# A change to a kernel

A Trainium2 kernel in raw Bass. Each change is traced through the code before it is run; then its result is given, and at the end why.

## The kernel

This version passes the check below. Parts that the changes do not touch are left out, as marked.

~~~python
from contextlib import ExitStack
import concourse.bass as bass
from concourse import mybir
F32 = mybir.dt.float32
BF16 = mybir.dt.bfloat16
I32 = mybir.dt.int32
U32 = mybir.dt.uint32
ALU = mybir.AluOpType
ACT = mybir.ActivationFunctionType
AX = mybir.AxisListType.X
P = 128
TPG = 4
GROUP = P * TPG
TOP = 128
# ... lines 15 to 18 left out
ROOT = float(P) ** -0.5
# ... lines 20 to 23 left out
class Plan:
    def __init__(self, nodes, edges):
        self.N, self.E = nodes, edges
        self.DS, self.ES, self.AS = 2, 2, 2
        groups = (edges + GROUP - 1) // GROUP
        self.EG = groups
        self.E_ROUNDS = (groups + self.ES - 1) // self.ES
        self.A_ROUNDS = (groups + self.AS - 1) // self.AS
        self.AG = self.EG + 1
        self.EP = self.AG * GROUP
        self.ET = self.AG * TPG
        self.NF = nodes // GROUP
        self.DG = ceil_to((nodes + GROUP - 1) // GROUP, self.DS)
        self.R = self.DG * GROUP
        self.D_ROUNDS = self.DG // self.DS
        self.FOUND = groups * TPG
        self.EARLY, self.MIDDLE = 176, 8
# ... lines 41 to 46 stand in the diff
        assert self.NG <= P and self.FOUND <= 2 * self.DG and (nodes - self.NF * GROUP) % TPG == 0
def tiles(ap):
    return ap.rearrange("p (t f) -> p t f", t=TPG)
def over(ap, n):
    return ap.unsqueeze(2).to_broadcast([ap.shape[0], ap.shape[1], n])
def each(ap, n):
    return ap.unsqueeze(1).to_broadcast([ap.shape[0], n, ap.shape[1]])
# ... lines 54 to 58 left out
class Flow:
    def __init__(self, groups, slots, period, at, step, tail=1):
        self.groups, self.slots, self.period, self.step = groups, slots, period, step
        self.rounds = in_slot(groups, slots, 0)
        self.order = sorted((time % period, k, int(time // period)) for k, time in enumerate(at))
        behind = max(late for _, _, late in self.order)
        self.first = -(-behind // slots) + 1
        self.looped = max(self.first, self.rounds - tail)
# ... lines 67 to 76 left out
    def head(self):
        return self.rounds_of(range(min(self.first, self.rounds)))
    def loop(self, eng):
        if self.looped > self.first:
            with eng.Fori(self.first, self.looped) as i:
                for _, k, slot, j in self.one_round(i):
                    self.step(k, slot, j)
    def rest(self):
        return self.rounds_of(range(self.looped, self.rounds + self.first - 1))
# ... lines 86 to 116 left out
    def sb(self, name, shape, dt=F32):
        return self.nc.alloc_sbuf_tensor(name, shape, dt)
# ... lines 119 to 124 left out
class Norm:
    def __init__(self, mem, name, S, per, squares=True, stats=False, by_scalar=False):
        self.per, self.mem = per, mem
# ... lines 128 to 206 left out
    def scale_moments(self, dve, i, s, j, out, y):
        self.wait_for_root(dve, i, s, j)
        for t in range(TPG):
            c = slice(t * P, (t + 1) * P)
            ins = dve.tensor_scalar(out[:, c], y[:, c], self.mv[s][:, t, 0:1], self.rstd[s][:, t:t + 1],
                                    ALU.subtract, ALU.mult)
# ... lines 213 to 230 left out
class Weights:
    def __init__(self, nc):
        mem = Mem(nc)
# ... lines 234 to 264 left out
        self.own = mem.sb("w_own", [P, 3, P])
# ... lines 266 to 283 left out
def fold_weights(nc, A, W, bank):
    mem = Mem(nc)
# ... lines 286 to 297 left out
    loaded, made, step = mem.sem("f_loaded"), mem.sem("f_pool_made"), mem.sem("f_vector_step")
# ... lines 299 to 318 left out
    def gpsimd(pool):
# ... lines 320 to 322 left out
        pool.memset(W.heads[:], float(depth) ** -0.5).then_inc(made, 1)
# ... lines 324 to 327 left out
        pool.affine_select(out=W.ident[:], in_=W.ident[:], compare_op=ALU.is_equal, fill=0.0,
                           base=0, pattern=[[1, P]], channel_multiplier=-1).then_inc(made, 1)
        pool.affine_select(out=heads, in_=heads, compare_op=ALU.is_ge, fill=0.0, base=0,
                           pattern=[[-depth, HEADS], [0, depth]], channel_multiplier=1).then_inc(made, 1)
        pool.wait_ge(made, 7)
        pool.affine_select(out=heads, in_=heads, compare_op=ALU.is_ge, fill=0.0, base=depth - 1,
                           pattern=[[depth, HEADS], [0, depth]], channel_multiplier=-1).then_inc(made, 1)
    def vector(dve):
        steps = [0]
        def then(ins):
            ins.then_inc(step, 1)
            steps[0] += 1
            dve.wait_ge(step, steps[0])
# ... lines 341 to 347 left out
        def split(out, x, member):
            n, m = x.shape
            high, middle, low, sum_ = (part3[k][0:n, 0:m] for k in range(4))
            then(dve.tensor_copy(high, x))
            then(dve.tensor_tensor(x, x, high, ALU.subtract))
            then(dve.tensor_copy(middle, x))
            then(dve.tensor_tensor(x, x, middle, ALU.subtract))
            then(dve.tensor_copy(low, x))
            then(dve.tensor_scalar(sum_, high, member[0], None, ALU.mult))
            then(dve.scalar_tensor_tensor(sum_, middle, member[1], sum_, ALU.mult, ALU.add))
            then(dve.scalar_tensor_tensor(sum_, low, member[2], sum_, ALU.mult, ALU.add))
# ... lines 359 to 383 left out
        for k in range(3):
# ... lines 385 to 389 left out
            then(dve.tensor_copy(W.own[:, k, :], bank[2][:, 0:P]))
# ... lines 391 to 398 left out
        then(dve.tensor_tensor(W.own[:, 0, :], W.own[:, 0, :], W.pna_dense[:], ALU.add))
# ... lines 400 to 455 left out
class EdgeData:
    def __init__(self, nc, plan):
        mem = Mem(nc)
        self.src0 = mem.sb("e_src0", [P, plan.LT], I32)
        self.src = mem.sb("e_src", [P, plan.LT], I32)
        self.coef = mem.sb("e_coef", [P, plan.LT])
        self.dst0 = mem.sb("e_dst0", [P, plan.ET], I32)
        self.src_first = mem.sb("e_src_first", [P, plan.LT], I32)
        self.out = mem.sb("e_out", [P, plan.ET], I32)
        self.out_first = mem.sb("e_out_first", [P, plan.ET], I32)
        self.last = mem.sb("e_last", [P, plan.ET])
        self.dinv = mem.sb("e_dinv", [P, plan.ET])
        self.amp = mem.sb("e_amp", [P, plan.ET])
        self.att = mem.sb("e_att", [P, plan.ET])
class OwnRows:
    def __init__(self, nc, plan):
        mem = Mem(nc)
        self.own = mem.sb("o_own", [P, plan.ET, 3])
        self.moved = mem.sem("o_moved")
# ... lines 475 to 481 stand in the diff
def scan_rows(nc, A, D, W, plan, ready, turned, back, tokens):
    EG = plan.AG
    mem = Mem(nc)
    dst, prev = mem.sb("r_dst", [EG, GROUP], I32), mem.sb("r_prev", [EG, GROUP], I32)
    wt = mem.sb("r_wt", [EG, GROUP])
    keep, low = mem.sb("r_keep", [EG, GROUP], BF16), mem.sb("r_low", [EG, GROUP], BF16)
    ones, zeros = mem.sb("r_ones", [EG, GROUP]), mem.sb("r_zeros", [EG, GROUP])
    whole = mem.sb("r_whole", [EG, GROUP])
# ... lines 490 to 494 left out
    loaded, step, stored = mem.sem("r_loaded"), mem.sem("r_vector_step"), mem.sem("r_stored")
# ... lines 496 to 501 left out
    def sync_store(sp):
        sp.wait_ge(full, 1)
        sp.dma_start(D["keep"], keep[:]).then_inc(stored, 16)
        sp.dma_start(D["low"], low[:]).then_inc(stored, 16)
        sp.dma_start(D["rcount"], inv[:]).then_inc(stored, 16)
        sp.wait_ge(stored, 48)
# ... lines 508 to 510 left out
    def vector(dve):
        steps = [0]
        def then(ins):
            ins.then_inc(step, 1)
            steps[0] += 1
            dve.wait_ge(step, steps[0])
        dve.wait_ge(begun, 3)
        dve.wait_ge(loaded, 48)
        then(dve.tensor_tensor(keep[:], dst[:], prev[:], ALU.is_equal))
        then(dve.tensor_scalar(low[:], keep[:], -1.0, -LOW, ALU.add, ALU.mult))
        then(dve.tensor_tensor_scan(part[0][:], keep[:], ones[:], 0.0, ALU.mult, ALU.add))
        then(dve.tensor_tensor_scan(part[1][:], keep[:], wt[:], 0.0, ALU.mult, ALU.add))
        dve.tensor_tensor_scan(whole[:], keep[:], zeros[:], 1.0, ALU.mult, ALU.add).then_inc(ends, 1)
# ... lines 524 to 535 left out
    def tensor_lines(pe):
        ready(pe)
        pe.wait_ge(ends, 1)
        last = slice(GROUP - 1, GROUP)
        for k, rows in enumerate((part[0], part[1], whole)):
            mm = pe.transpose(turned[0:1, k * P:k * P + EG], rows[:, last], W.ident[0:EG, 0:EG])
# ... lines 542 to 554 left out
    def counts(dve):
        dve.wait_ge(turned_counts, 1)
        return [tokens[:, k * TPG * EG:(k + 1) * TPG * EG].rearrange("p (t g) -> p g t", t=TPG) for k in range(2)]
    return dict(sync=sync, sync_store=sync_store, vector_begin=vector_begin, vector=vector, vector_last=vector_last,
                tensor_lines=tensor_lines, tensor_back=tensor_back, tensor_counts=tensor_counts, counts=counts)
def edge_tables(nc, A, D, W, Ed, Own, plan, counts):
    C, ET, EG = plan.C, plan.ET, plan.AG
    mem = Mem(nc)
    nxt, prev = mem.sb("t_next", [P, ET], I32), mem.sb("t_prev", [P, ET], I32)
# ... lines 564 to 569 stand in the diff
    base = mem.sb("t_base", [P, C, 3])
# ... lines 571 to 577 stand in the diff
        for out, src in ((dsti[:], "dst_tok"), (nxt[:], "next_tok"), (prev[:], "prev_tok"), (Ed.coef[:, 0:ET], "w_tok"), (Ed.src0[:, 0:ET], "src_tok"),
                         (Ed.dst0[:], "dst0_tok")):
# ... lines 580 to 592 stand in the diff
            steps[0] += 1
            dve.wait_ge(step, steps[0])
        flat = lambda ap: ap.rearrange("p (g t) -> p g t", t=TPG)
# ... lines 596 to 607 stand in the diff
        then(dve.tensor_tensor(square[:], Ed.dinv[:], Ed.dinv[:], ALU.mult))
        then(dve.scalar_tensor_tensor(square[:], square[:], -0.5, deg[:], ALU.mult, ALU.mult))
        then(dve.scalar_tensor_tensor(Ed.dinv[:], square[:], 1.5, Ed.dinv[:], ALU.add, ALU.mult))
        dve.tensor_copy(Own.own[:, :, 1], Ed.dinv[:]).then_inc(tabled, 1)
    def vector_first(dve):
        def then(ins):
            ins.then_inc(step, 1)
# ... lines 615 to 622 stand in the diff
        dve.reciprocal(Ed.att[:], Ed.amp[:])
    def scalar_root(act):
        act.wait_ge(degs, 1)
        act.activation(Ed.dinv[:], deg[:], ACT.Sqrt).then_inc(rooted, 1)
    def scalar(act):
        act.wait_ge(tabled, 1)
        act.activation(Ed.amp[:], cnt[:], ACT.Ln, bias=1.0).then_inc(logged, 1)
    def gpsimd(pool):
# ... lines 631 to 636 stand in the diff
    def done(eng):
        eng.wait_ge(tabled, 1)
        eng.wait_ge(stored, 16)
    return dict(sync=sync, sync_base=sync_base, vector_begin=vector_begin, vector=vector, vector_first=vector_first,
                vector_scalers=vector_scalers, scalar_root=scalar_root, scalar=scalar, gpsimd=gpsimd, done=done)
def scores(nc, A, W, plan, score):
    N, Q = plan.N, plan.Q
    mem = Mem(nc)
# ... lines 645 to 660 left out
    def load(act, j):
        whole = [g for g in members[j] if g < plan.NF]
# ... lines 663 to 665 left out
        for q, g in enumerate(members[j]):
            if g >= plan.NF:
                parts = (N - g * GROUP) // TPG
# ... lines 669 to 706 left out
    for q in range(4):
# ... lines 708 to 710 left out
        if q * Q <= plan.NF < (q + 1) * Q and plan.NF < plan.NG:
            last = slice(0, N - plan.NF * GROUP)
            pieces = [p for p in pieces if p[0] != 32 * q] + [(32 * q, count + 1, last)]
            if count:
                pieces.append((32 * q, count, slice(last.stop, GROUP)))
    def move(act):
        act.wait_ge(cleared, 1)
        act.wait_ge(scored, Q)
        for first, count, cols in pieces:
            act.copy(score[first:first + count, cols], bank_score[first:first + count, cols]).then_inc(moved, 1)
# ... lines 721 to 723 left out
def top_nodes(nc, A, D, W, plan, score, scored, weight, bank):
    LEVELS, LISTS = 2, 8
    mem = Mem(nc)
    ROWS = (32, LISTS)
    v1, i1, n1 = mem.sb("k_v1", [P, TOP]), mem.sb("k_i1", [P, TOP], U32), mem.sb("k_n1", [P, TOP])
    n1i = mem.sb("k_n1i", [P, TOP], I32)
    basei, basef = mem.sb("k_basei", [P, 1 + LEVELS], I32), mem.sb("k_basef", [P, 1 + LEVELS])
# ... lines 731 to 734 left out
    fmi = [mem.sb(f"k_fmi{r}", [r, TOP], I32) for r in ROWS]
    placei, countingi = mem.sb("k_placei", [P, LISTS], I32), mem.sb("k_countingi", [P, TOP], I32)
# ... lines 737 to 740 left out
    before, after, rank = mem.sb("k_before", [P, LISTS]), mem.sb("k_after", [P, LISTS]), mem.sb("k_rank", [P, LISTS])
    member = mem.sb("k_member", [P, LISTS, TOP])
    ids = mem.sb("k_ids", [P, 2 + LEVELS], I32)
# ... lines 744 to 752 left out
    step, loaded, made = mem.sem("k_step"), mem.sem("k_loaded"), mem.sem("k_made")
# ... lines 754 to 777 left out
    def gpsimd(pool):
        pool.iota(basei[:], [[0, 1 + LEVELS]], base=0, channel_multiplier=GROUP).then_inc(made, 1)
        pool.wait_ge(made, 1)
        for n, r in enumerate(ROWS):
            pool.iota(basei[0:r, n + 1:n + 2], [[0, 1]], base=0, channel_multiplier=merged[n].shape[1]).then_inc(made, 1)
        pool.iota(placei[:], [[TOP, LISTS]], base=0, channel_multiplier=1).then_inc(made, 1)
        pool.iota(countingi[:], [[1, TOP]], base=0, channel_multiplier=0).then_inc(made, 1)
    def gpsimd_find(pool):
# ... lines 786 to 789 left out
        for k in range(LEVELS + 1):
            pool.indirect_dma_start(out=ids[:, k + 1:k + 2], out_offset=None, in_=D[f"top_id{LEVELS - k}"],
                                    in_offset=bass.IndirectOffsetOnAxis(ap=ids[:, k:k + 1], axis=0)).then_inc(found, 16)
            pool.wait_ge(found, 16 * (k + 1))
        pool.indirect_dma_start(out=xt[:], out_offset=None, in_=A["x"],
                                in_offset=bass.IndirectOffsetOnAxis(ap=ids[:, LEVELS + 1:], axis=0)).then_inc(found, 16)
# ... lines 796 to 834 left out
    def vector(dve):
        steps = [0]
        def then(ins):
            ins.then_inc(step, 1)
            steps[0] += 1
            dve.wait_ge(step, steps[0])
        def best(values, out, place):
            last = TOP // 8 - 1
            for r in range(TOP // 8):
                c = slice(8 * r, 8 * r + 8)
                then(dve.max(out[:, c], values[:]))
                if r == last:
                    dve.sem_inc(value_found, 1)
                then(dve.max_index(place[:, c], out[:, c], values[:]))
                if r < last:
                    then(dve.match_replace(values[:], out[:, c], values[:], LOW))
        def numbered(out, place, number, base):
            then(dve.tensor_copy(number[:], place[:]))
            then(dve.tensor_scalar(number[:], number[:], base, None, ALU.add))
# ... lines 854 to 909 left out
        then(dve.tensor_tensor(weight[:], w0[:], nn[:], ALU.subtract))
# ... lines 911 to 923 left out
def prelude(nc, A, D, W, Ed, Own, plan):
    Q = plan.Q
    mem = Mem(nc)
# ... lines 927 to 930 left out
    tables = edge_tables(nc, A, D, W, Ed, Own, plan, rows["counts"])
    marks = scores(nc, A, W, plan, score)
    top = top_nodes(nc, A, D, W, plan, score, marks["done"], weight, bank)
    with nc.Block() as block:
        @block.sync
        def _(sp):
            marks["sync"](sp)
            rows["sync"](sp)
            tables["sync"](sp)
            tables["sync_base"](sp)
# ... lines 941 to 945 left out
        def _(pool):
            tables["gpsimd"](pool)
            fold["gpsimd"](pool)
            top["gpsimd"](pool)
            tables["done"](pool)
# ... lines 951 to 957 left out
        def _(dve):
            marks["vector"](dve)
            rows["vector_begin"](dve)
            tables["vector_begin"](dve)
            marks["vector_window"](dve)
            rows["vector"](dve)
            tables["vector"](dve)
            rows["vector_last"](dve)
            tables["vector_first"](dve)
            fold["vector"](dve)
            top["vector"](dve)
            tables["vector_scalers"](dve)
        @block.scalar
        def _(act):
            marks["begin"](act)
            for j in range(Q):
                if j == 5:
                    tables["scalar_root"](act)
                marks["copy"](act, j)
            marks["move"](act)
            tables["scalar"](act)
# ... lines 979 to 994 left out
def dense_pass(nc, A, D, W, Ed, Own, Rows, banks, plan):
    S, N, DG, rounds = 2, plan.N, plan.DG, plan.D_ROUNDS
    mem = Mem(nc)
    sb = lambda n: [mem.sb(f"d_{n}{s}", [P, GROUP]) for s in range(S)]
# ... lines 999 to 1001 left out
    nT, h, y3, x3, x3T, h3, x4 = (sb(name) for name in ("nT", "h", "y3", "x3", "x3T", "h3", "x4"))
# ... lines 1003 to 1005 left out
    first = Norm(mem, "dn", S, 3)
    inner = Norm(mem, "di", S, 1)
    last = Norm(Mem(nc), "dl", S, 1, squares=False, stats=True)
# ... lines 1009 to 1027 left out
    def parts_of(g):
        return (N - g * GROUP) // TPG if isinstance(g, int) and g >= plan.NF else P
    def part(ap, g, width=P):
        return bass.AP(tensor=ap.tensor, offset=g * GROUP * width, ap=[[TPG * width, parts_of(g)], [1, TPG * width]])
    def sync(sp):
        t1, t2, t3 = (groups_of(D[f"x{k}"]) for k in (1, 2, 3))
        def step(k, s, i):
# ... lines 1035 to 1041 left out
            if k == LOAD_MORE:
# ... lines 1043 to 1045 left out
                sp.dma_start(more[s][0:parts_of(g), :], part(D["node_row"], g, MORE)).then_inc(more_loaded[s], 16)
# ... lines 1047 to 1050 left out
            if k == ST1:
                wait(sp, first.normed[s], first.nth(i, 0))
                sp.dma_start(t1[g], x1[s][:]).then_inc(st1[s], 16)
            if k == ST2:
                wait(sp, first.normed[s], first.nth(i, 1))
                sp.dma_start(t2[g], x2[s][:]).then_inc(st2[s], 16)
            if k == ST3:
                wait(sp, last.normed[s], i + 1)
                sp.dma_start(t3[g], x3[s][:]).then_inc(st3[s], 16)
            if k == ST4:
                wait(sp, final.normed[s], i + 1)
                sp.dma_start(part(D["out"], g), x4[s][0:parts_of(g), :]).then_inc(st4[s], 16)
        return Flow(DG, S, PERIOD, AT, step, tail=2)
    def stored(eng):
# ... lines 1065 to 1071 left out
    def pairs_read(eng):
        for s in range(S):
            eng.wait_ge(first.normed[s], first.per * rounds)
# ... lines 1075 to 1097 left out
    def y3_read(eng):
        for s in range(S):
            eng.wait_ge(last.normed[s], rounds)
# ... lines 1101 to 1103 left out
    def tensor(pe):
        def step(k, s, i):
            if k == TURN:
                wait(pe, loaded[s], 16 * i + 16)
                wait(pe, first.normed[s], first.per * i)
# ... lines 1109 to 1117 left out
            if k == N_TURN:
                wait(pe, first.normed[s], first.nth(i, 2))
# ... lines 1120 to 1131 left out
            if k == TURN3:
                wait(pe, last.normed[s], i + 1)
# ... lines 1134 to 1145 left out
    def scalar(act):
        def step(k, s, i):
# ... lines 1148 to 1150 left out
            if k == SQUARE0:
                wait(act, layers_made[s], i + 1)
                first.square(act, i, s, 0, both[s][:, :, 0, :])
            if k == SQUARE1:
                wait(act, combined[s], i + 1)
                first.square(act, i, s, 1, both[s][:, :, 1, :])
            if k == SCALE1:
                wait(act, st2[s], 16 * i)
                wait(act, added[s], i)
                wait(act, first.rooted[s], first.nth(i, 1))
                for t in range(TPG):
                    ins = act.activation(x2[s][:, t * P:(t + 1) * P], both[s][:, t, 1, :], ACT.Copy,
                                         scale=first.rstd[s][:, t:t + 1])
                ins.then_inc(first.normed[s], 1)
            if k == SQUARE2:
                wait(act, biased[s], i + 1)
                first.square(act, i, s, 2, both[s][:, :, 0, :])
# ... lines 1168 to 1179 left out
            if k == LAST:
                wait(act, st3[s], 16 * i)
                wait(act, x3_turned[s], i)
                last.scale_moments_by_scalar(act, i, s, 0, x3[s], y3[s])
# ... lines 1184 to 1192 left out
            if k == SCALE4:
                wait(act, st4[s], 16 * i)
                final.scale_by_scalar(act, i, s, 0, x4[s], bank_msg[s])
        return Flow(DG, S, PERIOD, AT, step)
    def gpsimd(pool):
        if plan.ET > plan.FOUND:
            pool.memset(Ed.src[:, plan.FOUND:plan.ET], 0)
            pool.memset(Ed.src_first[:, plan.FOUND:plan.ET], 0)
# ... lines 1201 to 1208 left out
        def step(k, s, i):
            if k in (FIND0, FIND1):
                find()
            for j, sum_ in enumerate((SUM0, SUM1, SUM2)):
                if k == (ROOT0, ROOT1, ROOT2)[j]:
                    first.root(pool, i, s, j, W.minus_half)
            if k == ADD:
                wait(pool, first.normed[s], first.nth(i, 1))
# ... lines 1217 to 1231 left out
        return Flow(DG, S, PERIOD, AT, step, tail=rounds)
    def vector(dve):
# ... lines 1234 to 1236 left out
        def step(k, s, i):
# ... lines 1238 to 1248 left out
            if k == BIAS:
                wait(dve, first.normed[s], first.nth(i, 1))
# ... lines 1251 to 1263 left out
            if k == JOIN:
                wait(dve, added[s], i + 1)
                wait(dve, inner.normed[s], i + 1)
                wait(dve, last.normed[s], i)
# ... lines 1268 to 1285 left out
class Gather:
# ... lines 1287 to 1289 left out
    def tile(self, pool, s, t, g):
        pool.indirect_dma_start(
            out=self.rows[s][:, t * P:(t + 1) * P], out_offset=None, in_=self.table,
            in_offset=bass.IndirectOffsetOnAxis(ap=self.index[:, g * TPG + t:g * TPG + t + 1], axis=0),
# ... lines 1294 to 1298 left out
def pos(ap, g):
    return ap[:, bass.ds(g * GROUP, GROUP)]
class EdgeRows:
    def __init__(self, nc, A, D, Ed, plan):
        mem = Mem(nc)
        self.A, self.D, self.Ed, self.count = A, D, Ed, plan.FOUND
        self.src = [mem.sb(f"g_src{s}", [P, TPG, WIDE]) for s in range(plan.ES)]
        self.own = mem.sb("g_own", [P, plan.EG * GROUP])
        self.src_landed, self.own_landed = mem.sems("g_src_landed", plan.ES), mem.sem("g_own_landed")
    def fetch_src(self, pool, g, t):
        s, at = g % len(self.src), g * TPG + t
        pool.indirect_dma_start(
            out=self.src[s][:, t, :], out_offset=None, in_=self.D["wide"],
            in_offset=bass.IndirectOffsetOnAxis(ap=self.Ed.src0[:, at:at + 1], axis=0),
# ... lines 1313 to 1315 left out
    def fetch_own(self, pool, at):
        pool.indirect_dma_start(
            out=self.own[:, at * P:(at + 1) * P], out_offset=None, in_=self.A["x"],
            in_offset=bass.IndirectOffsetOnAxis(ap=self.Ed.dst0[:, at:at + 1], axis=0),
# ... lines 1320 to 1322 left out
def gcn_edges(nc, A, D, W, Ed, Rows, dense, banks, plan):
    S, rounds = plan.ES, plan.E_ROUNDS
    mem = Mem(nc)
    rows = lambda n: [mem.sb(f"g_{n}{s}", [P, GROUP]) for s in range(S)]
    src = Rows.src
    u, y, x1, x1T, post, ownd, run, scaled = (dense[n] for n in ("h", "x1", "xT", "n", "x2", "nT", "x2b", "y3"))
    keep = [mem.sb(f"g_keep{s}", [P, GROUP], BF16) for s in range(S)]
# ... lines 1330 to 1333 left out
    last = Norm(Mem(nc), "gl", S, 1, squares=False, stats=True)
    (taken, weighed, own_weighed, src_turned, own_turned, masked, scanned, summed, made, mixed, x1_turned, x1_copied, post_made,
     amped, both, posted, stored, post_stored) = (mem.sems("g_" + n, S) for n in (
# ... lines 1337 to 1341 left out
    before = lambda i, s: i + 1 if s else i
    column = lambda ap, i, s, t: ap[:, bass.ds((i * S + s) * TPG + t, 1)]
    own = lambda i, s, t: Rows.own[:, bass.ds((i * S + s) * GROUP + t * P, P)]
# ... lines 1345 to 1367 left out
        return Flow(plan.EG, S, PERIOD, AT, step, tail=rounds)
    def scalar(act):
        def step(k, s, i):
# ... lines 1371 to 1387 left out
            if k == LAST:
                if opens(i, s):
                    dense["xT_read"](act)
                wait(act, stored[s], 16 * i)
# ... lines 1392 to 1408 left out
    def vector(dve):
        def step(k, s, i):
# ... lines 1411 to 1427 left out
            if k == OUTER:
# ... lines 1429 to 1431 left out
                wait(dve, last.normed[s], i)
# ... lines 1433 to 1452 left out
    def tensor(pe):
        def step(k, s, i):
# ... lines 1455 to 1470 left out
            if k == TURN1:
                wait(pe, last.normed[s], i + 1)
# ... lines 1473 to 1486 left out
    def sync(sp):
        def step(k, s, i):
            g = i * S + s
            if k == LOAD_KEEP:
                wait(sp, scanned[s], i)
                mem.settle(sp)
                sp.dma_start(keep[s][:], D["keep"][bass.ds(g, 1), :].to_broadcast([P, GROUP])).then_inc(masked[s], 16)
            if k == STORE:
                wait(sp, last.normed[s], i + 1)
                mem.settle(sp)
                sp.dma_start(table[g + plan.DG], x1[s][:]).then_inc(stored[s], 16)
# ... lines 1498 to 1502 left out
    def all_stored(eng):
        for s in range(S):
            eng.wait_ge(stored[s], 16 * in_slot(plan.EG, S, s))
            eng.wait_ge(post_stored[s], 16 * in_slot(plan.EG, S, s))
    return dict(sync=sync, tensor=tensor, scalar=scalar, gpsimd=gpsimd, vector=vector, stored=all_stored)
def node_and_first_edge_layer(nc, A, D, W, Ed, Own, plan):
    GAP = 59
    banks = [nc.alloc_psum_tensor(f"n_banks{k}", [P, 4 * GROUP], F32) for k in range(2)]
    Rows = EdgeRows(nc, A, D, Ed, plan)
    dense = dense_pass(nc, A, D, W, Ed, Own, Rows, banks, plan)
    edges = gcn_edges(nc, A, D, W, Ed, Rows, dense, banks, plan)
    with nc.Block() as block:
        @block.sync
        def _(sp):
            overlapped(sp, dense["sync"](sp), edges["sync"](sp), GAP)
            dense["stored"](sp)
            edges["stored"](sp)
        @block.tensor
        def _(pe):
            overlapped(pe, dense["tensor"](pe), edges["tensor"](pe), GAP)
        @block.scalar
        def _(act):
            overlapped(act, dense["scalar"](act), edges["scalar"](act), GAP)
        @block.gpsimd
        def _(pool):
            overlapped(pool, dense["gpsimd"](pool), edges["gpsimd"](pool), GAP)
        @block.vector
        def _(dve):
            overlapped(dve, dense["vector"](dve), edges["vector"](dve), GAP)
def pna_edges(nc, A, D, W, Ed, plan):
    S, rounds = plan.ES, plan.E_ROUNDS
    mem = Mem(nc)
# ... lines 1535 to 1539 left out
    low, keep = ([mem.sb(f"p_{n}{s}", [P, GROUP], BF16) for s in range(S)] for n in ("low", "keep"))
# ... lines 1541 to 1546 left out
    (turned, copied, made, negated, squared, maxed, minned, summed, square_summed, averaged, spread, m2_made, varied, clamped,
     rooted, tile_made, begun, amped, mixed, powered, counted, post_loaded, stored) = (mem.sems("p_" + n, S) for n in (
        "turned", "copied", "made", "negated", "squared", "maxed", "minned", "summed", "square_summed", "averaged", "spread",
        "m2_made", "varied", "clamped", "rooted", "tile_made", "begun", "amped", "mixed", "powered", "counted", "post_loaded",
        "stored"))
# ... lines 1552 to 1554 left out
    before = lambda i, s: i + 1 if s else i
# ... lines 1556 to 1564 left out
    with nc.Block() as block:
        @block.sync
        def _(sp):
            def step(k, s, i):
# ... lines 1569 to 1572 left out
                if k == LOAD_LOW:
# ... lines 1574 to 1576 left out
                    sp.dma_start(low[s][:], D["low"][bass.ds(i * S + s, 1), :].to_broadcast([P, GROUP])).then_inc(low_loaded[s], 16)
                if k == LOAD_KEEP:
# ... lines 1579 to 1581 left out
                    sp.dma_start(keep[s][:], D["keep"][bass.ds(i * S + s, 1), :].to_broadcast([P, GROUP])).then_inc(keep_loaded[s], 16)
# ... lines 1583 to 1587 left out
                if k == STORE:
                    wait(sp, norm.normed[s], i + 1)
                    mem.settle(sp)
                    sp.dma_start(tout[i * S + s + plan.DG], x2[s][:]).then_inc(stored[s], 16)
            pipelined(sp, plan.EG, S, PERIOD, AT, step)
            for s in range(S):
                sp.wait_ge(stored[s], 16 * in_slot(plan.EG, S, s))
        @block.gpsimd
        def _(pool):
            def step(k, s, i):
# ... lines 1598 to 1601 left out
                if k == POWER:
# ... lines 1603 to 1606 left out
                    pool.tensor_tensor(norm.rstd[s][:], norm.rstd[s][:], Ed.last[:, bass.ds((i * S + s) * TPG, TPG)],
# ... lines 1608 to 1638 left out
        def _(act):
            def step(k, s, i):
# ... lines 1641 to 1662 left out
                if k == SCALE:
                    wait(act, stored[s], 16 * i)
# ... lines 1665 to 1667 left out
        def _(dve):
# ... lines 1669 to 1672 left out
            end = slice(GROUP - 1, GROUP)
            def step(k, s, i):
                if k == SCAN_MAX:
# ... lines 1676 to 1679 left out
                    dve.tensor_tensor_scan(mx[s][:], low[s][:], bank_src[:], mx[s - 1][:, end], ALU.add, ALU.max).then_inc(maxed[s], 1)
                if k == SCAN_SUM:
# ... lines 1682 to 1684 left out
                    dve.tensor_tensor_scan(s1[s][:], keep[s][:], bank_src[:], s1[s - 1][:, end], ALU.mult, ALU.add).then_inc(summed[s], 1)
                if k == SCAN_MIN:
# ... lines 1687 to 1690 left out
                    dve.tensor_tensor_scan(mn[s][:], low[s][:], neg[s][:], mn[s - 1][:, end], ALU.add, ALU.max).then_inc(minned[s], 1)
                if k == SCAN_SQUARE:
# ... lines 1693 to 1695 left out
                    dve.tensor_tensor_scan(s2[s][:], keep[s][:], sqr[s][:], s2[s - 1][:, end], ALU.mult, ALU.add).then_inc(square_summed[s], 1)
# ... lines 1697 to 1706 left out
                if k == SUBTRACT:
                    wait(dve, spread[s], i + 1)
                    wait(dve, m2_made[s], i + 1)
                    dve.tensor_tensor(var[s][:], var[s][:], m2[s][:], ALU.subtract).then_inc(varied[s], 1)
# ... lines 1711 to 1713 left out
                if k in (MIX_A, MIX_B):
# ... lines 1715 to 1722 left out
                    for scale, n, first, done in ((Ed.amp, 1, begun, amped), (Ed.att, 2, amped, mixed)):
                        wait(dve, first[s], 2 * i + half + 1)
# ... lines 1725 to 1731 left out
def attention_edges(nc, A, D, W, Ed, plan):
    S, rounds = plan.AS, plan.A_ROUNDS
    mem = Mem(nc)
    rows = lambda n, cols=GROUP, dt=F32: [mem.sb(f"a_{n}{s}", [P, cols], dt) for s in range(S)]
    src, own, srcT, ownT, q, qk, gap, prob, pv, den, acc, o = (rows(n) for n in (
        "src", "own", "srcT", "ownT", "q", "qk", "gap", "prob", "pv", "den", "acc", "o"))
    yT, n, nT, h, n2, x2bT, y3, x3, broad = (rows(name) for name in ("yT", "n", "nT", "h", "n2", "x2bT", "y3", "x3", "broad"))
    peak, inv = rows("peak", GROUP + 1), rows("inv", TPG * HEADS)
    low, keep = rows("low", GROUP, BF16), rows("keep", GROUP, BF16)
    typ = [mem.sb(f"a_typ{s}", [3 * TYPES, GROUP], I32) for s in range(S)]
    hot = [mem.sb(f"a_hot{s}", [3 * TYPES, GROUP], BF16) for s in range(S)]
    bank_src, bank_own, bank_v, bank_fade, bank_y, bank_x = (mem.ps("a_b" + n) for n in ("src", "own", "v", "fade", "y", "x"))
    bank_ff = [mem.ps(f"a_bff{s}") for s in range(S)]
    outer, inner = Norm(mem, "an", S, 1), Norm(mem, "ai", S, 1)
    last = Norm(Mem(nc), "al", S, 1, squares=False, stats=True)
    gsrc = Gather(mem, "as", S, Ed.src, D["x2"], src)
    (own_loaded, types_loaded, low_loaded, keep_loaded, src_turned, src_copied, own_turned, own_spread, q_made, q_moved, k_made,
     matched, hot_made, logits, peaked, carried, differed, split, exped, v_made, weighed, prob_summed, values_summed, sum_turned,
     inverted, widened, spread, divided, out_made, residual, y_made, n_turned, n_copied, hidden, gelued, ff_made, evicted, ff_turned,
     biased, x_turned, joined, stored) = (mem.sems("a_" + name, S) for name in (
# ... lines 1752 to 1754 left out
        "n_turned", "n_copied", "hidden", "gelued", "ff_made", "evicted", "ff_turned", "biased", "x_turned", "joined", "stored"))
    began = mem.sem("a_began")
    tin, tout = groups_of(D["x2"]), groups_of(D["x3"])
    keep_row = D["keep"].rearrange("g f -> (g f)").unsqueeze(0)
# ... lines 1759 to 1761 left out
    before = lambda i, s: i + 1 if s else i
# ... lines 1763 to 1773 left out
    with nc.Block() as block:
        @block.sync
        def _(sp):
            def step(k, s, i):
                g = group(i, s)
                if k == LOAD_OWN:
                    wait(sp, own_turned[s], i)
                    mem.settle(sp)
                    sp.dma_start(own[s][:], tin[g + plan.DG]).then_inc(own_loaded[s], 16)
# ... lines 1783 to 1786 left out
                if k == LOAD_LOW:
                    wait(sp, peaked[s], i)
                    mem.settle(sp)
                    sp.dma_start(low[s][:], D["low"][bass.ds(g, 1), :].to_broadcast([P, GROUP])).then_inc(low_loaded[s], 16)
                if k == LOAD_KEEP:
                    wait(sp, own_spread[s], i)
                    mem.settle(sp)
                    sp.dma_start(keep[s][:], keep_row[:, bass.ds(g * GROUP + 1, GROUP)].to_broadcast([P, GROUP])).then_inc(keep_loaded[s], 16)
                if k == STORE:
                    wait(sp, last.normed[s], i + 1)
                    mem.settle(sp)
                    sp.dma_start(tout[g + plan.DG], x3[s][:]).then_inc(stored[s], 16)
            pipelined(sp, plan.EG, S, PERIOD, AT, step)
            for s in range(S):
                sp.wait_ge(stored[s], 16 * in_slot(plan.EG, S, s))
        @block.gpsimd
        def _(pool):
            pool.wait_ge(began, 2 * S + 4)
            def step(k, s, i):
# ... lines 1806 to 1821 left out
                if k == LAST_ROOT:
                    last.root(pool, i, s, 0, W.minus_half)
            pipelined(pool, plan.EG, S, PERIOD, AT, step, tail=rounds)
        @block.tensor
        def _(pe):
            def step(k, s, i):
# ... lines 1828 to 1831 left out
                if k == TURN_OWN:
                    wait(pe, own_loaded[s], 16 * i + 16)
                    wait(pe, q_moved[s - 1], before(i, s))
                    transpose_tiles(pe, bank_own, own[s], W.ident).then_inc(own_turned[s], 1)
# ... lines 1836 to 1885 left out
        def _(act):
            def step(k, s, i):
# ... lines 1888 to 1936 left out
                if k == LAST:
                    wait(act, stored[s], 16 * i)
                    last.scale_moments_by_scalar(act, i, s, 0, x3[s], y3[s])
            pipelined(act, plan.EG, S, PERIOD, AT, step)
        @block.vector
        def _(dve):
# ... lines 1943 to 1948 left out
            def step(k, s, i):
                if k == SPREAD_OWN:
# ... lines 1951 to 1956 left out
                    dve.tensor_tensor_scan(backward(ownT[s]), backward(keep[s]), backward(bank_own), ownT[s - 1][:, 0:1],
# ... lines 1958 to 1963 left out
                if k == PEAK:
# ... lines 1965 to 1969 left out
                    dve.tensor_tensor_scan(backward(peak[s][:, 0:GROUP]), backward(bank_fade), backward(low[s]), peak[s - 1][:, 0:1],
                                           ALU.max, ALU.add).then_inc(peaked[s], 1)
                if k == DIFFER:
# ... lines 1973 to 1975 left out
                    dve.tensor_tensor(gap[s][:], peak[s][:, 1:], bank_fade[:], ALU.subtract).then_inc(differed[s], 1)
# ... lines 1977 to 2021 left out
                if k == JOIN:
                    wait(dve, inner.normed[s], i + 1)
                    wait(dve, x_turned[s], i + 1)
                    wait(dve, last.normed[s], i)
                    dve.tensor_tensor(y3[s][:], n2[s][:], bank_x[:], ALU.add).then_inc(joined[s], 1)
                if k == MOMENTS:
                    wait(dve, joined[s], i + 1)
                    last.moments(dve, i, s, y3[s])
                if k == SHIFT:
                    last.shift_moments(dve, i, s, 0)
            pipelined(dve, plan.EG, S, PERIOD, AT, step)
def message_edges(nc, A, D, W, Ed, plan):
    S, rounds = plan.ES, plan.E_ROUNDS
    mem = Mem(nc)
    rows = lambda n: [mem.sb(f"m_{n}{s}", [P, GROUP]) for s in range(S)]
    src, own, srcT, ownT, mx, h, y, x4 = (rows(n) for n in ("src", "own", "srcT", "ownT", "mx", "h", "y", "x4"))
    wrow = [mem.sb(f"m_wrow{s}", [1, GROUP]) for s in range(S)]
    low = [mem.sb(f"m_low{s}", [P, GROUP], BF16) for s in range(S)]
# ... lines 2040 to 2043 left out
    (src_turned, src_copied, made, scanned, own_turned, own_copied, own_made, hidden, relued, out_made, residual, own_loaded,
     row_loaded, stored) = (mem.sems("m_" + n, S) for n in (
        "src_turned", "src_copied", "made", "scanned", "own_turned", "own_copied", "own_made", "hidden", "relued", "out_made",
        "residual", "own_loaded", "row_loaded", "stored"))
    began = mem.sem("m_began")
    tin = groups_of(D["x3"])
    low_row = D["low"].rearrange("g f -> (g f)").unsqueeze(0)
    group = lambda i, s: plan.EG - 1 - s - i * S
    before = lambda i, s: i + 1 if s else i
# ... lines 2053 to 2059 left out
    with nc.Block() as block:
        @block.sync
        def _(sp):
            def step(k, s, i):
                g = group(i, s)
                if k == LOAD_OWN:
# ... lines 2066 to 2068 left out
                    sp.dma_start(own[s][:], tin[g + plan.DG]).then_inc(own_loaded[s], 16)
                if k == LOAD_ROWS:
# ... lines 2071 to 2074 left out
                    sp.dma_start(low[s][:], low_row[:, bass.ds(g * GROUP + 1, GROUP)].to_broadcast([P, GROUP])).then_inc(row_loaded[s], 16)
            pipelined(sp, plan.EG, S, PERIOD, AT, step)
        @block.gpsimd
        def _(pool):
            def step(k, s, i):
                if k == FETCH0:
                    wait(pool, src_turned[s], i)
                if k in FETCH:
                    gsrc.tile(pool, s, FETCH.index(k), group(i, s))
                if k == SCATTER0:
                    wait(pool, norm.normed[s], i + 1)
                if k in SCATTER:
                    t = SCATTER.index(k)
# ... lines 2088 to 2094 stand in the diff
                pool.wait_ge(stored[s], in_slot(plan.EG, S, s) * 16 * TPG)
        @block.tensor
        def _(pe):
            def step(k, s, i):
                if k == TURN_SRC:
                    gsrc.arrived(pe, i, s)
                    wait(pe, scanned[s - 1], before(i, s))
                    transpose_tiles(pe, bank_src, src[s], W.ident).then_inc(src_turned[s], 1)
# ... lines 2103 to 2107 left out
                if k == TURN_OWN:
                    wait(pe, own_loaded[s], 16 * i + 16)
                    wait(pe, own_copied[s - 1], before(i, s))
                    transpose_tiles(pe, bank_own, own[s], W.ident).then_inc(own_turned[s], 1)
# ... lines 2112 to 2125 left out
        def _(act):
            def step(k, s, i):
# ... lines 2128 to 2144 left out
                if k == SCALE:
                    wait(act, norm.inverted[s], 4 * i + 4)
                    wait(act, stored[s], i * 16 * TPG)
                    norm.scale_by_scalar(act, i, s, 0, x4[s], y[s])
            pipelined(act, plan.EG, S, PERIOD, AT, step)
        @block.vector
        def _(dve):
# ... lines 2152 to 2154 left out
            def step(k, s, i):
                if k == SCAN:
# ... lines 2157 to 2160 left out
                    dve.tensor_tensor_scan(backward(mx[s]), backward(low[s]), backward(bank_src), mx[s - 1][:, 0:1],
                                           ALU.add, ALU.max).then_inc(scanned[s], 1)
                if k == RESIDUAL:
# ... lines 2164 to 2166 left out
                    dve.tensor_tensor(y[s][:], bank_out[s][:], own[s][:], ALU.add).then_inc(residual[s], 1)
                if k == SUM:
                    norm.sums(dve, i, s, 0)
                if k == NEWTON:
                    norm.wait_for_root(dve, i, s, 0)
            pipelined(dve, plan.EG, S, PERIOD, AT, step)
def build(nc, A, out, nodes, edges):
    plan = Plan(nodes, edges)
    EG, AG, R = plan.EG, plan.AG, plan.R
    D = {"out": out}
# ... lines 2177 to 2183 stand in the diff
        (f"top_id{n}", (r * TOP, 1), I32) for n, r in enumerate((P, 32, 8))
    ):
        D[n] = nc.dram_tensor("scratch_" + n, shape, dt, kind="Internal").ap()
    W = Weights(nc)
    Ed = EdgeData(nc, plan)
    Own = OwnRows(nc, plan)
    with nc.cleanup_on_exit():
# ... lines 2191 to 2198 left out
def laid_out(inputs):
    import numpy as np
    a = {k: np.asarray(v) for k, v in inputs.items()}
    nodes, edges = a["x"].shape[0], a["src"].shape[0]
    plan = Plan(nodes, edges)
    def by_row(v, fill, shift=0):
        flat = np.full(plan.EP + 2, fill, v.dtype)
        flat[1:edges + 1] = v
        if shift < 0:
            flat[0] = -1
        return np.ascontiguousarray(flat[1 + shift:1 + shift + plan.EP].reshape(plan.AG, GROUP))
    def by_tile(v):
        return np.ascontiguousarray(v.reshape(plan.AG, P, TPG).transpose(1, 0, 2).reshape(P, plan.ET))
# ... lines 2212 to 2214 left out
    out = {
        "x": a["x"], "x_wide": np.concatenate([a["x"], np.zeros((nodes, MORE), np.float32)], axis=1),
        "dst_row": by_row(a["dst"], nodes), "prev_row": by_row(a["dst"], nodes, -1), "w_row": by_row(a["edge_weight"], 0),
        "type_row": by_row(a["edge_type_8"], 0),
        "dst_tok": by_tile(by_row(a["dst"], nodes)), "next_tok": by_tile(by_row(a["dst"], nodes, 1)),
        "prev_tok": by_tile(by_row(a["dst"], nodes, -1)),
# ... lines 2221 to 2239 left out
    return out, nodes, edges
def kernel(**inputs):
    import numpy as np
    import concourse.bacc as bacc
    from concourse.bass_utils import run_bass_kernel_spmd
    arrays, nodes, edges = laid_out(inputs)
    nc = bacc.Bacc("TRN2", target_bir_lowering=False, num_devices=1)
    A, fed = {}, {}
# ... lines 2248 to 2254 stand in the diff
~~~

## The check

Each version is built for the chip and then run in the instruction-level simulator with its race detector on. The run must end, and the outputs must be finite and agree with the reference within bounds. A version can fail by a data race, a semaphore race, a deadlock, NaN or inf, wrong values, a read of memory that it has not written, or a refusal by the build. The simulator fills memory that was never written with NaN and refuses most reads of bytes that still belong to an earlier tile.

## Change 1, to the kernel above

~~~diff
--- before.py
+++ after.py
@@ -41,6 +41,7 @@
         self.REST = self.FOUND - self.EARLY - self.MIDDLE
         self.LT = self.ET
         self.C = (nodes + P - 1) // P
+        self.SPARE = P
         self.NG = ceil_to(nodes, GROUP) // GROUP
         self.Q = min(32, self.NG)
         assert self.EP > edges and self.AG <= P
@@ -475,7 +476,7 @@
     def scatter(self, pool, D, Ed, plan, t):
         pool.indirect_dma_start(
             out=D["node_row"], out_offset=bass.IndirectOffsetOnAxis(ap=Ed.out[:, t:t + 1], axis=0),
-            in_=self.own[:, t, :], in_offset=None, bounds_check=plan.N - 1, oob_is_err=False,
+            in_=self.own[:, t, :], in_offset=None,
         ).then_inc(self.moved, 16)
     def settled(self, eng, plan):
         eng.wait_ge(self.moved, 16 * plan.FOUND)
@@ -564,6 +565,7 @@
     dsti = mem.sb("t_dst", [P, ET], I32)
     cnt, end = mem.sb("t_cnt", [P, ET]), mem.sb("t_end", [P, ET])
     first = mem.sb("t_first", [P, ET])
+    spare_i, spare = mem.sb("t_spare_i", [P, 1], I32), mem.sb("t_spare", [P, 1])
     deg, square = mem.sb("t_deg", [P, ET]), mem.sb("t_square", [P, ET])
     pos = mem.sb("t_pos", [P, ET], I32)
     base_i = mem.sb("t_base_i", [P, C], I32)
@@ -571,7 +573,6 @@
     loaded, step, stored = mem.sem("t_loaded"), mem.sem("t_vector_step"), mem.sem("t_stored")
     made, logged, tables = mem.sem("t_pool_made"), mem.sem("t_logged"), mem.sem("t_tables")
     degs, rooted, tabled = mem.sem("t_degs"), mem.sem("t_rooted"), mem.sem("t_tabled")
-    NONE = float(1 << 22)
     LOADS = 6
     steps = [0]
     def sync(sp):
@@ -580,13 +581,14 @@
             sp.dma_start(out, A[src]).then_inc(loaded, 16)
     def sync_base(sp):
         sp.wait_ge(tables, 3)
-        sp.dma_start(D["node_row"].rearrange("(p c) k -> p c k", p=P), base[:]).then_inc(stored, 16)
+        sp.dma_start(D["node_row"][0:P * C, :].rearrange("(p c) k -> p c k", p=P), base[:]).then_inc(stored, 16)
     def vector_begin(dve):
-        dve.wait_ge(made, 2)
+        dve.wait_ge(made, 3)
         dve.tensor_copy(base[:, :, 0], base_i[:]).then_inc(tables, 1)
         dve.memset(base[:, :, 1], 1.0).then_inc(tables, 1)
         dve.tensor_copy(base[:, :, 2], base_i[:]).then_inc(tables, 1)
         dve.tensor_copy(Own.own[:, :, 0], pos[:]).then_inc(tables, 1)
+        dve.tensor_copy(spare[:], spare_i[:]).then_inc(tables, 1)
     def vector(dve):
         def then(ins):
             ins.then_inc(step, 1)
@@ -596,12 +598,13 @@
         count, weight = counts(dve)
         dve.tensor_scalar(flat(deg[:]), weight, 1.0, None, ALU.add).then_inc(degs, 1)
         then(dve.tensor_copy(flat(cnt[:]), count))
-        dve.wait_ge(tables, 4)
+        dve.wait_ge(tables, 5)
         then(dve.scalar_tensor_tensor(Own.own[:, :, 2], Own.own[:, :, 0], 1.0, cnt[:], ALU.add, ALU.subtract))
         dve.wait_ge(loaded, 16 * LOADS)
         then(dve.tensor_tensor(Ed.last[:], dsti[:], nxt[:], ALU.not_equal))
-        then(dve.tensor_scalar(end[:], Ed.last[:], -NONE, NONE, ALU.mult, ALU.add))
-        then(dve.tensor_tensor(end[:], end[:], dsti[:], ALU.add))
+        then(dve.tensor_scalar(end[:], dsti[:], spare[:, 0:1], None, ALU.subtract))
+        then(dve.tensor_tensor(end[:], end[:], Ed.last[:], ALU.mult))
+        then(dve.tensor_scalar(end[:], end[:], spare[:, 0:1], None, ALU.add))
         then(dve.tensor_copy(Ed.out[:], end[:]))
         dve.wait_ge(rooted, 1)
         then(dve.reciprocal(Ed.dinv[:], Ed.dinv[:]))
@@ -615,8 +618,8 @@
             steps[0] += 1
             dve.wait_ge(step, steps[0])
         then(dve.tensor_tensor(first[:], dsti[:], prev[:], ALU.not_equal))
-        then(dve.tensor_scalar(first[:], first[:], -NONE, NONE, ALU.mult, ALU.add))
-        then(dve.tensor_tensor(first[:], first[:], dsti[:], ALU.add))
+        then(dve.scalar_tensor_tensor(first[:], dsti[:], spare[:, 0:1], first[:], ALU.subtract, ALU.mult))
+        then(dve.tensor_scalar(first[:], first[:], spare[:, 0:1], None, ALU.add))
         then(dve.tensor_copy(Ed.out_first[:], first[:]))
     def vector_scalers(dve):
         dve.wait_ge(logged, 1)
@@ -631,6 +634,7 @@
         pool.iota(pos[:].rearrange("p (g t) -> p g t", t=TPG), [[GROUP, EG], [1, TPG]], base=plan.R,
                   channel_multiplier=TPG).then_inc(made, 1)
         pool.iota(base_i[:], [[1, C]], base=0, channel_multiplier=C).then_inc(made, 1)
+        pool.iota(spare_i[:], [[0, 1]], base=plan.N, channel_multiplier=1).then_inc(made, 1)
         if plan.LT > ET:
             pool.memset(Ed.src0[:, ET:], 0)
             pool.memset(Ed.coef[:, ET:], 0.0)
@@ -2088,7 +2092,7 @@
                     at = group(i, s) * TPG + t
                     pool.indirect_dma_start(
                         out=D["out"], out_offset=bass.IndirectOffsetOnAxis(ap=Ed.out_first[:, at:at + 1], axis=0),
-                        in_=x4[s][:, t * P:(t + 1) * P], in_offset=None, bounds_check=plan.N - 1, oob_is_err=False,
+                        in_=x4[s][:, t * P:(t + 1) * P], in_offset=None,
                     ).then_inc(stored[s], 16)
             pipelined(pool, plan.EG, S, PERIOD, AT, step, tail=rounds)
             for s in range(S):
@@ -2177,7 +2181,7 @@
     for k in (1, 2, 3):
         D[f"x{k}"] = nc.dram_tensor(f"table_x{k}", (R + EG * GROUP, P), F32, kind="Internal").ap()
     for n, shape, dt in (
-        ("node_row", (P * plan.C, 3), F32), ("keep", (AG, GROUP), BF16), ("low", (AG, GROUP), BF16),
+        ("node_row", (P * plan.C + plan.SPARE, 3), F32), ("keep", (AG, GROUP), BF16), ("low", (AG, GROUP), BF16),
         ("rcount", (AG, GROUP), F32),
         ("post", (EG * GROUP, P), F32), ("wide", (nodes, WIDE), F32),
     ) + tuple((f"top_val{n}", (r * TOP, 1), F32) for n, r in enumerate((P, 32))) + tuple(
@@ -2248,7 +2252,7 @@
     for name, v in arrays.items():
         fed["in_" + name] = v
         A[name] = nc.dram_tensor("in_" + name, v.shape, mybir.dt.from_np(v.dtype), kind="ExternalInput").ap()
-    out = nc.dram_tensor("out_rows", (nodes, P), F32, kind="ExternalOutput").ap()
+    out = nc.dram_tensor("out_rows", (nodes + P, P), F32, kind="ExternalOutput").ap()
     build(nc, A, out, nodes, edges)
     r = run_bass_kernel_spmd(nc, [fed], core_ids=[0])
-    return r.results[0]["out_rows"]
+    return r.results[0]["out_rows"][0:nodes]
~~~

### Trace

1. The diff, hunk by hunk.
   - Plan gains `SPARE = P`, which is 128.
   - `OwnRows.scatter` into `D["node_row"]` loses `bounds_check` and `oob_is_err`.
   - `edge_tables` gains SBUF `t_spare_i` [P,1] I32 and `t_spare` [P,1] F32, and `NONE` goes.
   - `sync_base` writes rows 0 to P*C-1 of a longer `node_row`. `vector_begin` waits `made` 3 and does a fifth `tables` increment.
   - `vector` waits `tables` 5 and builds `end`, hence `Ed.out`, by subtract, multiply, add.
   - `vector_first` builds `first`, hence `Ed.out_first`, in two operations.
   - Pool adds an iota for `spare_i`.
   - The message scatter into `D["out"]` loses its bounds check. `node_row` gets P*C+128 rows, `out_rows` gets nodes+128, and the result is sliced to `[0:nodes]`.

2. Who writes the new operands? `pool.iota(spare_i[:], [[0, 1]], base=plan.N, channel_multiplier=1).then_inc(made, 1)` gives partition p the value N+p. It is the third `made` increment in `tables["gpsimd"]`, and the vector wait of 3 needs all three, in whatever order they land. `made` here is `t_pool_made`; the fold's and the top's have other names. The read of `spare_i` is covered.

3. `tables` counts base 0, memset, base 2, Own position, spare: 1 to 5, all from VectorE, which the Trainium skill gives as strict FIFO. `sync_base` waits 3, so it sees the three parts of `base`. `vector` waits 5, so `spare[:]` has been written before it becomes a pointer scalar. That also covers the stale same-engine scalar read of which the skill warns in its VectorE page, since the semaphore is attached to the writer. `vector_first` runs later on that queue.

4. Arithmetic of `end`. With flag 1: (dst - (N+p))*1 + (N+p) = dst. With flag 0: N+p. All values are integers converted to fp32, exact below 2^24, and the old constant 1<<22 needed that range too. In `vector` each of these operations goes through `then`, so each waits for its producer. In `vector_first`, `scalar_tensor_tensor(first, dsti, spare, first, subtract, mult)` gives (dst-spare)*first, then spare is added. The same two results follow. The in-place use has equal input and output patterns. The operands are SBUF tensors on full partitions from partition 0, so no quadrant difference arises.

5. Are the indices in bounds without the check? Flag 0 gives at most N+127. `node_row` has P*C+128 rows and P*C >= N, so N+127 is inside. `out_rows` has N+128 rows, so N+127 is its last. Padding tokens have dst = nodes. The first padding token has prev different, so its index in `out_first` is N: formerly dropped, now a legal row. No access leaves the tensors.

6. Do real rows keep their values? For `Ed.out` a real dst is named only by its run's last edge, for `out_first` only by its first edge. Spare rows start at N. The dense reads use `parts_of(g)`, which trims the partial group to N rows, and its `D["out"]` store does the same. The host slices at nodes. Junk in the spare rows reaches no printed consumer, so wrong values do not follow. The source tiles were computed over whole [P,GROUP] before too, so the NaN question gains no new compute read.

7. Base store against scatter: `sync_base` covers rows N to P*C-1, which are spare rows when P*C > N. `done` on Pool waits `stored` 16 before the prelude block ends. Pool issues the scatters after that wait, so these two are ordered.

8. Question: what orders two scatters on one spare row? Earlier, an unflagged edge carried at least 1<<22 and wrote nothing. Now every unflagged edge on partition p, in every column, writes row N+p. Take the message scatter. Its body is `at = group(i, s) * TPG + t`, then the indirect DMA with `.then_inc(stored[s], 16)`. Within one group t runs 0, 1, 2, 3. The only wait on this Pool path is `if k == SCATTER0: wait(pool, norm.normed[s], i + 1)`, which is for the source. No wait on `stored` stands between t=0 and t=3.

9. First trip, slot 0, i=0: four DMAs raise `stored[0]` by 16 each to 64. Act waits `stored[s], i * 16 * TPG`: 0 at i=0, 64 at i=1. That orders the four of one round before the next round of the same slot through x4 and `normed`. It does not order the four among themselves, nor slot 0 with slot 1, whose semaphores are separate. The last trip is closed by the final wait of both slots.

10. Do two of the four really meet? By `by_tile`, partition p holds tokens 4p to 4p+3 of the group. A padding run longer than a few tokens has flag 0 throughout after its first token, and a run of equal dst covering several of these tokens has flag 0 in adjacent columns. Then columns t and t+1 both name row N+p of `out_rows` with different x4 bytes. A run of three edges at one dst starting at 4p gives t=1 and t=2 such a meeting. The drawn sizes are not printed, but repeated dst is what the run scans exist for. A token with index N from the first padding edge can also meet partition 0's spare row inside a single DMA.

11. Does the common Pool queue order them? The Trainium skill's DMA page says that two DMAs on one queue are not ordered in their writes, and that the completion semaphore is the ordering available. So these are write-after-write accesses to the same DRAM bytes with nothing between them.

12. The same question for `OwnRows.scatter`: each column t issues a DMA with `.then_inc(self.moved, 16)`, and `settled` waits `16 * plan.FOUND`, the sum of all columns. The call lines are left out, so waits there are unknown. The message scatter stands on printed lines alone.

13. Could the checker miss it? Before the change the scatters of a round also targeted one DRAM tensor unordered and passed, so whole-tensor overlap is not what it reports. The rows were then disjoint; now they coincide. Whether indirect destinations are tracked by their real rows is not shown, which leaves some room for a pass.

14. Forecast: semaphores, arithmetic and bounds close, and the values below row N stay right. The remaining fault is the unordered rewriting of spare rows N+p in `out_rows` by the indirect DMAs of one group, expected as a data race on DRAM.

Verdict before the run: it fails with a data race (chance of passing: 36 in 100).

### Result

The version failed with a data race.

~~~text
RaceCondition: Single-core race (core 0)
WRITE(scratch_node_row) without proper synchronization with prior op WRITE(scratch_node_row) that updates o_moved to 16, but this WRITE only waited on o_moved >= 0. Both are SDMA packets (numbered per (queue, engine) ring, over the whole run, in the order their producers registered them): prior is packet #0 on SWDGE queue 0 (qPoolDynamic) engine 0; current is packet #1 on SWDGE queue 0 (qPoolDynamic) engine 0: same ring (engine 0), but no packet from #0 up to (not including) #1 carries DMB or WB, and a bit on the later packet itself orders nothing before it. Remedy: DMB or WB on the earlier pa [cut]
Prior Instruction I-145 :  PL DMACopy out=[dt.float32@scratch_node_row_set:[[3, 50176], [1, 3]]] in=[dt.float32@o_own_set:[[600, 128], [1, 3]], dt.int32@e_out_set:[[200, 128], [1, 1]], R[Pool_last_index_143]] queue=qPoolDynamic mode=Copy oob_is_err=True cce_op=AluOpType.bypass single_packet=False ant_dge_precooked=False  update:S[o_moved]+=16
Current Instruction I-148 :  PL DMACopy out=[dt.float32@scratch_node_row_set:[[3, 50176], [1, 3]]] in=[dt.float32@o_own_set+3:[[600, 128], [1, 3]], dt.int32@e_out_set+1:[[200, 128], [1, 1]], R[Pool_last_index_146]] queue=qPoolDynamic mode=Copy oob_is_err=True cce_op=AluOpType.bypass single_packet=False ant_dge_precooked=False  update:S[o_moved]+=16
~~~

## Trying a fix

Steps 8 to 12 find it. I-145 and I-148 are columns 0 and 1 of `e_out`, both writing `scratch_node_row`; the current write waits for `o_moved >= 0`. Distinct rows per token, from `Own.own[:, :, 0]`, cure both scatters, duplicates inside one DMA included; waits would not.

~~~diff
--- before.py
+++ after.py
@@ -42,5 +42,5 @@
         self.LT = self.ET
         self.C = (nodes + P - 1) // P
-        self.SPARE = P
+        self.SPARE = self.R + self.EP - nodes
         self.NG = ceil_to(nodes, GROUP) // GROUP
         self.Q = min(32, self.NG)
@@ -566,5 +566,4 @@
     cnt, end = mem.sb("t_cnt", [P, ET]), mem.sb("t_end", [P, ET])
     first = mem.sb("t_first", [P, ET])
-    spare_i, spare = mem.sb("t_spare_i", [P, 1], I32), mem.sb("t_spare", [P, 1])
     deg, square = mem.sb("t_deg", [P, ET]), mem.sb("t_square", [P, ET])
     pos = mem.sb("t_pos", [P, ET], I32)
@@ -584,10 +583,9 @@
         sp.dma_start(D["node_row"][0:P * C, :].rearrange("(p c) k -> p c k", p=P), base[:]).then_inc(stored, 16)
     def vector_begin(dve):
-        dve.wait_ge(made, 3)
+        dve.wait_ge(made, 2)
         dve.tensor_copy(base[:, :, 0], base_i[:]).then_inc(tables, 1)
         dve.memset(base[:, :, 1], 1.0).then_inc(tables, 1)
         dve.tensor_copy(base[:, :, 2], base_i[:]).then_inc(tables, 1)
         dve.tensor_copy(Own.own[:, :, 0], pos[:]).then_inc(tables, 1)
-        dve.tensor_copy(spare[:], spare_i[:]).then_inc(tables, 1)
     def vector(dve):
         def then(ins):
@@ -599,11 +597,11 @@
         dve.tensor_scalar(flat(deg[:]), weight, 1.0, None, ALU.add).then_inc(degs, 1)
         then(dve.tensor_copy(flat(cnt[:]), count))
-        dve.wait_ge(tables, 5)
+        dve.wait_ge(tables, 4)
         then(dve.scalar_tensor_tensor(Own.own[:, :, 2], Own.own[:, :, 0], 1.0, cnt[:], ALU.add, ALU.subtract))
         dve.wait_ge(loaded, 16 * LOADS)
         then(dve.tensor_tensor(Ed.last[:], dsti[:], nxt[:], ALU.not_equal))
-        then(dve.tensor_scalar(end[:], dsti[:], spare[:, 0:1], None, ALU.subtract))
+        then(dve.tensor_tensor(end[:], dsti[:], Own.own[:, :, 0], ALU.subtract))
         then(dve.tensor_tensor(end[:], end[:], Ed.last[:], ALU.mult))
-        then(dve.tensor_scalar(end[:], end[:], spare[:, 0:1], None, ALU.add))
+        then(dve.tensor_tensor(end[:], end[:], Own.own[:, :, 0], ALU.add))
         then(dve.tensor_copy(Ed.out[:], end[:]))
         dve.wait_ge(rooted, 1)
@@ -619,6 +617,7 @@
             dve.wait_ge(step, steps[0])
         then(dve.tensor_tensor(first[:], dsti[:], prev[:], ALU.not_equal))
-        then(dve.scalar_tensor_tensor(first[:], dsti[:], spare[:, 0:1], first[:], ALU.subtract, ALU.mult))
-        then(dve.tensor_scalar(first[:], first[:], spare[:, 0:1], None, ALU.add))
+        then(dve.tensor_tensor(end[:], dsti[:], Own.own[:, :, 0], ALU.subtract))
+        then(dve.tensor_tensor(first[:], first[:], end[:], ALU.mult))
+        then(dve.tensor_tensor(first[:], first[:], Own.own[:, :, 0], ALU.add))
         then(dve.tensor_copy(Ed.out_first[:], first[:]))
     def vector_scalers(dve):
@@ -635,5 +634,4 @@
                   channel_multiplier=TPG).then_inc(made, 1)
         pool.iota(base_i[:], [[1, C]], base=0, channel_multiplier=C).then_inc(made, 1)
-        pool.iota(spare_i[:], [[0, 1]], base=plan.N, channel_multiplier=1).then_inc(made, 1)
         if plan.LT > ET:
             pool.memset(Ed.src0[:, ET:], 0)
@@ -2253,5 +2251,5 @@
         fed["in_" + name] = v
         A[name] = nc.dram_tensor("in_" + name, v.shape, mybir.dt.from_np(v.dtype), kind="ExternalInput").ap()
-    out = nc.dram_tensor("out_rows", (nodes + P, P), F32, kind="ExternalOutput").ap()
+    out = nc.dram_tensor("out_rows", (nodes + Plan(nodes, edges).SPARE, P), F32, kind="ExternalOutput").ap()
     build(nc, A, out, nodes, edges)
     r = run_bass_kernel_spmd(nc, [fed], core_ids=[0])
~~~

`pos` gives every token its own value, from `plan.R` to `plan.R + plan.EP - 1`, all inside the enlarged tensors. Padding's index N meets none: token 0 alone could equal it, and its `prev` of -1 keeps it flagged. The waits return to 2 and 4, and SBUF use falls. Two risks remain: unwritten spare rows of `out_rows` before the slice, and a detector that treats a scatter without a bounds check as touching the whole tensor. Chance of passing: 66 in 100.

The patched version passed the check.

The pass bears out separate rows for `node_row`, and the detector did not object to the missing bounds check. It does not prove the `out_first` hunks alone, and the patched version was not run on a chip. The patch cures the overlap, adds no wait between the scatters and gives up the 128-row spare area. "Steps 8 to 12 find it" overstates step 12: "waits there are unknown". "waits would not" can hold only for `out_rows`, where the first padding token's index N may meet partition 0's spare row inside one DMA. In `node_row` every padding token, the last included, is unflagged, so only partition 0's spare row has index N; no DMA there names a row twice, and waits between the columns would order that scatter.

## Why change 1 failed

The rule is that writes of two DMAs to the same bytes, with no drain or barrier between them, need a wait that shows the first one complete; the Trainium skill's DMA page gives the wait on its completion semaphore, and a shared queue or ring does not replace that wait. Before the change `bounds_check=plan.N - 1, oob_is_err=False` dropped every unflagged edge, whose index was at least 1<<22, so the unordered scatters had only disjoint rows to write.

On a chip the writes are equally unordered, but on the printed lines spare rows are never used: `parts_of(g)` trims reads and the host slices `[0:nodes]`.

The trace in hindsight. Steps 8 and 11 decided it. Step 14 is false where it places "The remaining fault" in "spare rows N+p in `out_rows`": `node_row` has the same fault, and the message reports that one first. Step 12 had set that scatter aside because waits on left-out lines were unknown; the message shows that none on `o_moved` stood between the two columns. The doubt in step 13 is settled in practice: coinciding rows are reported, while the patched version, with a separate row per token and equally few waits, passes. The second scatter, in `out_rows`, is likely a race as well, but no run reports it; the patched version gives it separate rows too.

To carry over. When dropped scatter indices are redirected to dump rows, check that no two unordered scatter DMAs share a dump row, and that no single DMA names one twice, even if nobody reads it. One row per partition is not enough when several columns are scattered by separate DMAs with no completion wait, drain or barrier between them.
